# A change to a kernel

A Trainium2 kernel in raw Bass. Each change is traced through the code before it is run; then its result is given, and at the end why.

## The inputs

From the reference program:

~~~python
kernel_name = 'mk_seq_preln_d1_jaxref_r8_93ebb0'
_drawn_inputs = setup_inputs
def setup_inputs(seed: int=0):
    np.random.seed(seed)
    _w = jnp.asarray
    def _L0_attn_setup():
        import jax, jax.numpy as jnp
        import numpy as np
        from jax import lax
        N_EMBD = 128
        N_HEAD = 16
        HEAD_DIM = N_EMBD // N_HEAD
        EPS = 1e-06
        B, T = (4, 256)
        def _feature_map(x):
            return jax.nn.elu(x) + 1.0
        key = jax.random.key(seed)
        ks = jax.random.split(key, 5)
        scale = 1.0 / np.sqrt(N_EMBD)
        return {'x': jax.random.normal(ks[0], (B, T, N_EMBD), jnp.float32), 'W_attn': jax.random.normal(ks[1], (N_EMBD, 3 * N_EMBD), jnp.float32) * scale, 'b_attn': jax.random.normal(ks[2], (3 * N_EMBD,), jnp.float32) * 0.01, 'W_proj': jax.random.normal(ks[3], (N_EMBD, N_EMBD), jnp.float32) * scale, 'b_proj': jax.random.normal(ks[4], (N_EMBD,), jnp.float32) * 0.01}
    _L0_attn_in = _L0_attn_setup()
    def _L0_ffn_setup():
        import jax, jax.numpy as jnp
        import numpy as np
        B, S, D = (4, 256, 128)
        EXP = 4
        H = EXP * D
        E = 8
        TOP_K = 2
        key = jax.random.key(seed)
        ks = jax.random.split(key, 8)
        scale1 = 1.0 / np.sqrt(D)
        scale2 = 1.0 / np.sqrt(H)
        x = jax.random.normal(ks[0], (B, S, D), dtype=jnp.float32)
        W1 = jax.random.uniform(ks[1], (E, D, H), jnp.float32, -scale1, scale1)
        b1 = jax.random.uniform(ks[2], (E, H), jnp.float32, -scale1, scale1)
        W2 = jax.random.uniform(ks[3], (E, H, D), jnp.float32, -scale2, scale2)
        b2 = jax.random.uniform(ks[4], (E, D), jnp.float32, -scale2, scale2)
        Wr = jax.random.uniform(ks[5], (D, E), jnp.float32, -scale1, scale1)
        br = jax.random.uniform(ks[6], (E,), jnp.float32, -scale1, scale1)
        return {'input_emb': x, 'W1': W1, 'b1': b1, 'W2': W2, 'b2': b2, 'Wr': Wr, 'br': br}
    _L0_ffn_in = _L0_ffn_setup()
    _d = {'L0_attn_x': _L0_attn_in['x'], 'L0_attn_W_attn': _L0_attn_in['W_attn'], 'L0_attn_b_attn': _L0_attn_in['b_attn'], 'L0_attn_W_proj': _L0_attn_in['W_proj'], 'L0_attn_b_proj': _L0_attn_in['b_proj'], 'L0_ffn_W1': _L0_ffn_in['W1'], 'L0_ffn_b1': _L0_ffn_in['b1'], 'L0_ffn_W2': _L0_ffn_in['W2'], 'L0_ffn_b2': _L0_ffn_in['b2'], 'L0_ffn_Wr': _L0_ffn_in['Wr'], 'L0_ffn_br': _L0_ffn_in['br']}
    _x0 = _d['L0_attn_x']
    _d['L0_attn_x'] = jax.random.normal(jax.random.fold_in(jax.random.key(seed), 1), (16, 256, 128), dtype=_x0.dtype)
    del _x0
    return _d
def setup_inputs(seed=0):
    import zlib
    import numpy as np
    out = dict(_drawn_inputs(seed))
    spreads = {}
    factors = {'L0_attn_b_attn': 3.594, 'L0_attn_b_proj': 3.761, 'L0_ffn_b1': 3.826, 'L0_ffn_b2': 3.225}
    for name, (base, spread) in spreads.items():
        noise = np.random.default_rng([zlib.crc32(name.encode()), seed]).standard_normal(out[name].shape)
        drawn = base * np.exp(spread * noise) if base else spread * noise
        out[name] = jnp.asarray(drawn.astype(out[name].dtype))
    for name, factor in factors.items():
        out[name] = (out[name] * factor).astype(out[name].dtype)
    return out
~~~

## The kernel

This version passes the check below. Parts that the changes do not touch are left out, as marked.

~~~python
from contextlib import ExitStack
import concourse.bass as bass
from concourse import mybir
F32 = mybir.dt.float32
F16 = mybir.dt.float16
BF16 = mybir.dt.bfloat16
I32 = mybir.dt.int32
ALU = mybir.AluOpType
ACT = mybir.ActivationFunctionType
AX = mybir.AxisListType
def block_kernel(nc, x_d, wqkv_d, bqkv_d, wproj_d, bproj_d, w1_d, b1_d, w2_d, b2_d, wr_d, br_d, out_d):
    P = 128
    SEQS, T, D = x_d.shape
    NT = SEQS * T // P
    U = SEQS
    TPU = T // P
    H, DH = 16, D // 16
    E, _, HID = w1_d.shape
    HC = HID // P
    LN_EPS, DEN_EPS = 1e-5, 1e-6
    LOADS = 4
    TPL = NT // LOADS
    UPL = TPL // TPU
# ... lines 24 to 31 left out
    B_ROWS = 96
    AHEAD = 4
    TOP = 2
    GPB = 2
    SLOTS = GPB * P
# ... lines 37 to 43 stand in the diff
    G_LAST = [G_U0[g] + GROUPS[g] - 1 for g in range(NG)]
    assert sum(GROUPS) == U
    ended_by = {G_LAST[g]: g for g in range(NG)}
    in_group = [g for g in range(NG) for _ in range(GROUPS[g])]
    SCATTERS = 2 * NT
    W_CHUNK = 2
    XG = 4
# ... lines 51 to 59 stand in the diff
        def sem(name):
            return ctx.enter_context(nc.semaphore(name))
        ps = ctx.enter_context(nc.psum_tensor("ps", [P, 8, 512], F32))
        x = sb("x", [P, NT, D])
# ... lines 64 to 71 stand in the diff
        wraw = sb("wraw", [P, 2 * E * HID])
        kvt = sb("kvt", [P, RING, TPU, KVN])
        qk = sb("qk", [P, NT, 2 * D])
        v = sb("v", [P, NT, D])
        work = sb("work", [P, TPU * NPL * D])
# ... lines 77 to 83 stand in the diff
        b1s = sb("b1s", [P, E * HC])
# ... lines 85 to 87 left out
        ident = sb("ident", [P, P])
        tri = sb("tri", [P, P])
        ones = sb("ones", [P, P])
# ... lines 91 to 95 left out
        ints = sb("ints", [P, NT], I32)
        col_i = sb("col_i", [P, 1], I32)
        col = sb("col", [P, 1])
# ... lines 99 to 105 stand in the diff
        shift = sb("shift", [P, 2, NT])
# ... lines 107 to 109 left out
        xsT = sb("xsT", [P, 3, T])
# ... lines 111 to 117 stand in the diff
        prod = sb("prod", [P, TOP, max(GROUPS) * TPU, E])
        pos_f = sb("pos_f", [P, TOP, NT])
        pos_i = sb("pos_i", [P, TOP, NT], I32)
        sc = sb("sc", [P, 24])
        wm = sb("wm", [P, 2, E])
# ... lines 123 to 132 stand in the diff
        w2p = w2[:, :, :, :, :].rearrange("p e c w d -> p (e c) w d")
# ... lines 134 to 137 left out
        def places(region):
            at = [0]
            def place(n, dt=F32):
                words = n if dt in (F32, I32) else n // 2
                at[0] += words
                assert at[0] <= region.shape[1]
                piece = region[:, at[0] - words:at[0]]
# ... lines 145 to 153 stand in the diff
        pre = in_w(2 * HC * SLOTS).rearrange("p (b c n) -> p b c n", b=2, c=HC)
        hh = in_w(2 * HC * SLOTS, F16).rearrange("p (b c n) -> p b c n", b=2, c=HC)
        hl = in_w(2 * HC * SLOTS, F16).rearrange("p (b c n) -> p b c n", b=2, c=HC)
        xg_w = in_w(XG * GPB * ROW).rearrange("p (b n) -> p b n", b=XG)
        xg = xg_w.rearrange("p b (g w) -> p b g w", g=GPB)
# ... lines 159 to 164 left out
        w2_in = sem("w2_in")
# ... lines 166 to 176 stand in the diff
        shift_done = sem("shift_done")
        norm_done = sem("norm_done")
# ... lines 179 to 201 left out
        yT_out = sem("yT_out")
        proj_done = sem("proj_done")
        x2_done = sem("x2_done")
# ... lines 205 to 212 left out
        x2T_out = sem("x2T_out")
        lg_done = sem("lg_done")
        lg_out = sem("lg_out")
        picked_done = sem("picked_done")
        rank_done = sem("rank_done")
        rank_out = sem("rank_out")
# ... lines 219 to 221 left out
        diag_done = sem("diag_done")
        spread_done = sem("spread_done")
        table_done = sem("table_done")
        loaded = [sem(f"loaded{b}") for b in range(XG)]
        yid_done = sem("yid_done")
# ... lines 227 to 230 left out
        hi_done = sem("hi_done")
# ... lines 232 to 238 stand in the diff
        mix_half = sem("mix_half")
# ... lines 240 to 242 left out
        def tiles(t, u):
            return t[:, u * TPU:(u + 1) * TPU]
# ... lines 245 to 248 left out
        def slots_of(g):
            first = G_U0[g] * TPU + g
            return slice(first, first + group_tiles(g) + 1)
        def turns_before(g):
            return sum(2 if n > 2 else 1 for n in GROUPS[:g])
# ... lines 254 to 256 left out
        def _(sp):
            for g in range(LOADS):
                sp.dma_start(x[:, g * TPL:(g + 1) * TPL, :], xv[:, g * TPL:(g + 1) * TPL, :]).then_inc(x_in[g], 16)
# ... lines 260 to 269 stand in the diff
            sp.dma_start(b2p[:, :, :], b2_parts).then_inc(b2_in, 16)
            sp.wait_ge(table_done, 2)
# ... lines 272 to 274 left out
            for n in range(NBLK):
# ... lines 276 to 278 left out
                if n >= XG:
                    sp.wait_ge(turn_done, n - XG + 1)
# ... lines 281 to 288 stand in the diff
            for t in range(0, NT, 2):
                sp.wait_ge(mix_done, t + 2)
                sp.dma_start(ov[:, t:t + 2, :], x[:, t:t + 2, :]).then_inc(out_done, 16)
            sp.wait_ge(out_done, 16 * (NT // 2))
        @block.gpsimd
        def _(pool):
            nc.gpsimd.memset(ident[:], 0.0).then_inc(pchain, 1)
            nc.gpsimd.memset(ones[:], 1.0).then_inc(pchain, 1)
            nc.gpsimd.memset(neghalf[:], -0.5).then_inc(const_done, 1)
            nc.gpsimd.memset(neg1[:], -1.0).then_inc(const_done, 1)
# ... lines 299 to 305 stand in the diff
            nc.gpsimd.affine_select(out=tri[:], in_=ones[:], compare_op=ALU.is_ge, fill=0.0, base=0,
# ... lines 307 to 319 stand in the diff
            nc.gpsimd.iota(ints[:, 0:E], [[1, E]], base=0, channel_multiplier=0).then_inc(late_done, 1)
            nc.gpsimd.iota(col_i[:], [[0, 1]], base=0, channel_multiplier=1).then_inc(late_done, 1)
            pool.wait_ge(late_done, 5)
# ... lines 323 to 328 left out
            nc.gpsimd.tensor_scalar(iota8[:], iota[:], float(-E), None, ALU.add).then_inc(late_done, 1)
            nc.gpsimd.tensor_scalar(base_h[:, :, :], iota[0:1, :].unsqueeze(1).broadcast_to([1, max(GROUPS) * TPU, E]),
                                    float(REGION), None, ALU.mult).then_inc(late_done, 1)
# ... lines 332 to 343 stand in the diff
                if u >= RING:
# ... lines 345 to 360 left out
            def layer_norm_2(g):
                gt = tiles_of(g)
                pool.wait_ge(stats2_done, g + 1)
                nc.gpsimd.tensor_tensor(rstd[:, 1, gt], lnt[:, 4, gt], neghalf[:, gt], ALU.pow).then_inc(rstd2_done, 1)
                pool.wait_ge(rstd2_done, g + 1)
                nc.gpsimd.tensor_tensor(shift[:, 1, gt], lnt[:, 3, gt], rstd[:, 1, gt], ALU.mult).then_inc(shift2_done, 1)
            def scatter_x(n):
# ... lines 368 to 370 left out
                pool.wait_ge(xl_done, t // TPU + 1)
# ... lines 372 to 384 stand in the diff
                if s + 2 < U:
                    kv_products(s + 2)
                if s >= 1:
# ... lines 388 to 424 stand in the diff
                act.wait_ge(shift_done, u // UPL + 1)
                if u >= AHEAD:
                    act.wait_ge(xT_done, u - AHEAD + 1)
                for a in range(TPU):
                    t = u * TPU + a
                    ins = nc.scalar.activation(xn1[:, u % AHEAD, a], x[:, t], ACT.Identity, bias=shift[:, 0, t:t + 1],
                                               scale=rstd[:, 0, t:t + 1])
                ins.then_inc(norm_done, 1)
            def features(u):
# ... lines 434 to 437 left out
                nc.scalar.activation(e_s[:, par].rearrange("p t d -> p (t d)"), ps[:, 2 + par, :], ACT.Exp, bias=neg1[:, :]
# ... lines 439 to 445 stand in the diff
                features(u)
                if u + AHEAD < U:
# ... lines 448 to 459 left out
            def copy_yT(u):
                act.wait_ge(yT_done, u + 1)
                if u >= 2:
                    act.wait_ge(proj_done, u - 1)
                nc.scalar.activation(xT_s[:, u % 2, :], ps[:, 6, 0:T], ACT.Copy).then_inc(yT_out, 1)
            def copy_x2(u):
                act.wait_ge(proj_done, u + 1)
                nc.scalar.activation(tiles(x, u), ps[:, 7, 0:T].rearrange("p (a d) -> p a d", a=TPU), ACT.Copy).then_inc(x2_done, 1)
            def norm_2(g):
                act.wait_ge(shift2_done, g + 1)
                for i in range(GROUPS[g]):
                    u = G_U0[g] + i
                    if u >= 4:
                        act.wait_ge(xl_done, u - 3)
                        act.wait_ge(x2T_done, turns_before(in_group[u - 4] + 1))
                    for a in range(TPU):
                        t = u * TPU + a
                        ins = nc.scalar.activation(xs[:, u % 4, a], x[:, t], ACT.Identity, bias=shift[:, 1, t:t + 1],
                                                   scale=rstd[:, 1, t:t + 1])
                    ins.then_inc(xs_done, 1)
                    act.wait_ge(xs_done, u + 1)
                    nc.scalar.activation(tiles(rows_h, u)[:, :, 0:D], xs[:, u % 4], ACT.Copy).then_inc(xh_done, 1)
            def copy_x2T(g):
                n = min(GROUPS[g], 2) * T
                act.wait_ge(x2T_done, turns_before(g) + 1)
                if g >= 1:
                    act.wait_ge(lg_done, g)
                nc.scalar.activation(xsT[:, 0:2, :].rearrange("p u t -> p (u t)")[:, 0:n], ps[:, 6, 0:n], ACT.Copy).then_inc(x2T_out, 1)
                if GROUPS[g] > 2:
                    act.wait_ge(x2T_done, turns_before(g) + 2)
                    nc.scalar.activation(xsT[:, 2, :], ps[:, 7, 0:T], ACT.Copy).then_inc(x2T_out, 1)
            def copy_logits(g):
                act.wait_ge(lg_done, g + 1)
                nc.scalar.activation(lg[:, tiles_of(g), :], ps[:, 7, 0:group_tiles(g) * E].rearrange("p (t e) -> p t e", e=E),
# ... lines 494 to 515 stand in the diff
                act.wait_ge(turn_done, n + 1)
# ... lines 517 to 523 left out
                nc.scalar.activation(hh[:, n % 2], pre[:, n % 2], ACT.Relu).then_inc(hi_done, 1)
# ... lines 525 to 531 stand in the diff
            copy_turned(1)
# ... lines 533 to 542 left out
        def _(dve):
            count = {"chain": 0}
            def link(ins):
                count["chain"] += 1
                ins.then_inc(chain, 1)
                dve.wait_ge(chain, count["chain"])
            def moments(t0, t1, sign):
# ... lines 550 to 554 left out
                link(nc.vector.scalar_tensor_tensor(out=l[5], in0=l[1], scalar=0.25, in1=l[1], op0=ALU.mult, op1=ALU.mult))
                nc.vector.tensor_scalar(l[3], l[0], 0.5 * sign, None, ALU.mult)
# ... lines 557 to 568 stand in the diff
                nc.vector.tensor_copy(out[0:1], twice(bias_high[0:1, cols])).then_inc(bias_done, 1)
                nc.vector.tensor_copy(out[32:33], twice(bias_mid[32:33, cols])).then_inc(bias_done, 1)
                nc.vector.tensor_tensor(out[64:65], twice(bias_rest[64:65, cols]), twice(bias_mid[64:65, cols]),
# ... lines 572 to 578 stand in the diff
            def group_moments(g):
                dve.wait_ge(bn_done, (g + 1) * TPL)
# ... lines 581 to 676 left out
            def moments_2(g):
                gt = tiles_of(g)
                dve.wait_ge(bn2_done, gt.stop)
                moments(gt.start, gt.stop, -1.0)
                variance(gt.start, gt.stop, 1.0 / X_SCALE ** 2).then_inc(stats2_done, 1)
            def split_low(g):
                for u in range(G_U0[g], G_LAST[g] + 1):
                    dve.wait_ge(xh_done, u + 1)
                    nc.vector.tensor_tensor(tiles(rows_h, u)[:, :, D:2 * D], xs[:, u % 4], tiles(rows_h, u)[:, :, 0:D],
                                            ALU.subtract).then_inc(xl_done, 1)
            def choose(g):
                gt = tiles_of(g)
# ... lines 689 to 706 stand in the diff
                    nc.vector.tensor_reduce(picked[:, mine.stop, :], picked[:, mine, :].rearrange("p t e -> p e t"), AX.X,
                                            ALU.add).then_inc(picked_done, 1)
            def positions(g):
                gt = tiles_of(g)
                n = group_tiles(g)
                dve.wait_ge(rank_done, g + 1)
                rank = ps[:, 7, T:T + n * E].rearrange("p (t e) -> p t e", e=E)
                ins = nc.vector.tensor_tensor(prod[:, :, 0:n, :], hot[:, :, gt, :], rank.unsqueeze(1).broadcast_to([P, TOP, n, E]),
                                              ALU.mult)
                ins.then_inc(rank_out, 1)
# ... lines 717 to 749 stand in the diff
                link(nc.vector.tensor_copy(cnt8[:, 1], ps[:, 6, 0:E]))
                link(nc.vector.tensor_scalar(cnt_i[:, :], cnt8[:, 1], float(SLOTS - 1), None, ALU.add))
# ... lines 752 to 764 left out
                link(nc.vector.scalar_tensor_tensor(out=t1[:, 7:8], in0=t1[:, 1:2], scalar=float(REGION), in1=t1[:, 6:7],
                                                    op0=ALU.mult, op1=ALU.add))
                nc.vector.tensor_scalar(t1[:, 8:9], t1[:, 1:2], float(E - 1), None, ALU.min).then_inc(chain, 1)
# ... lines 768 to 779 stand in the diff
            dve.wait_ge(gexp_done, 1)
            link(nc.vector.tensor_scalar(r1[:, 2, :], r1[:, 4, :], 1.0, None, ALU.add))
# ... lines 782 to 797 left out
            def hidden_low(n):
# ... lines 799 to 801 left out
                nc.vector.scalar_tensor_tensor(out=hl[:, n % 2], in0=pre[:, n % 2], scalar=0.0, in1=hh[:, n % 2],
                                               op0=ALU.max, op1=ALU.subtract).then_inc(lo_done, 1)
# ... lines 804 to 812 stand in the diff
            hidden_pre(0)
            for n in range(NBLK):
# ... lines 815 to 819 left out
            def mix(t):
# ... lines 821 to 825 left out
                nc.vector.scalar_tensor_tensor(out=xt, in0=yg[:, t, 1], scalar=r1[:, 7, t:t + 1], in1=xt,
                                               op0=ALU.mult, op1=ALU.add).then_inc(mix_done, 1)
            for t in range(NT):
# ... lines 829 to 835 stand in the diff
                    pe.wait_ge(xT_out, u - 1)
                for a in range(TPU):
                    ins = nc.tensor.transpose(ps[:, u % 2, a * P:(a + 1) * P], xn1[:, u % AHEAD, a], ident[:, :])
                ins.then_inc(xT_done, 1)
# ... lines 840 to 846 stand in the diff
                if u >= 2:
# ... lines 848 to 853 left out
                for a in range(TPU):
# ... lines 855 to 857 left out
                    ins = nc.tensor.matmul(ps[:, 4 + par, a * D:(a + 1) * D], xT, wqkv[:, 2 * D:3 * D],
# ... lines 859 to 884 left out
            def turn_y(u):
# ... lines 886 to 888 left out
                for a in range(TPU):
                    ins = nc.tensor.transpose(ps[:, 6, a * P:(a + 1) * P], y_s[:, u % 2, a], ident[:, :])
                ins.then_inc(yT_done, 1)
            def proj(u):
# ... lines 893 to 900 stand in the diff
                                           start=False, stop=(a == TPU - 1))
                ins.then_inc(proj_done, 1)
            def turn_x2(g, bank, first, n, spaced):
                for i in range(n):
                    u = first + i
                    pe.wait_ge(xs_done, u + 1)
                    for a in range(TPU):
# ... lines 908 to 942 stand in the diff
                nc.tensor.matmul(o, before_h[:, :], flat(picked[:, mine.start + 1:mine.stop, :]), start=False, stop=False)
                for i in range(n):
                    tail = picked[:, mine.start + i, :].unsqueeze(1).broadcast_to([P, n - i, E])
                    ins = nc.tensor.matmul(ps[:, 7, T + i * E:T + n * E].rearrange("p (t e) -> p t e", e=E), ones_h[:, :], tail,
                                           start=False, stop=(i == n - 1))
                ins.then_inc(rank_done, 1)
            pe.wait_ge(xT_out, U)
            pe.wait_ge(phi_done, U)
# ... lines 951 to 983 stand in the diff
            pe.wait_ge(table_done, 2)
# ... lines 985 to 1065 left out
~~~

## The check

Each version is built for the chip and then run in the instruction-level simulator with its race detector on. The run must end, and the outputs must be finite and agree with the reference within bounds. A version can fail by a data race, a semaphore race, a deadlock, NaN or inf, wrong values, a read of memory that it has not written, or a refusal by the build. The simulator fills memory that was never written with NaN and refuses most reads of bytes that still belong to an earlier tile. The race detector takes semaphore waits and drains, with what follows from them, as order. Queue order serves between TensorE's matmuls and transposes, except in the row-tile case below; on another engine it does not order a compute instruction's write after an earlier compute instruction's read, whatever the distance. It also counts as data races, when nothing orders them, two engines on one PSUM bank and 32-partition quadrant, reads included; two matmuls from different row tiles of one tiling mode into one bank and quadrant; and two Pool instructions in which different Q7 cores both read or both write the same 16 partitions, the cores being counted from each operand's start partition. A wait on an engine's compute instruction covers its earlier compute instructions. Most reads of SBUF or PSUM bytes last written under another tensor's name are refused, padding included.

## Change 1, to the kernel above

~~~diff
--- before.py
+++ after.py
@@ -37,7 +37,7 @@
     NBLK = TOP * NT // GPB + E - 1
     REGION = NT * P
     ROW = D + 2
-    TRASH = TOP * NT * P
+    YROWS = TOP * NT * P
     GROUPS = [3, 3, 3, 2, 2, 2, 1]
     NG = len(GROUPS)
     G_U0 = [sum(GROUPS[:g]) for g in range(NG)]
@@ -51,9 +51,9 @@
     xv = x_d.rearrange("s (a p) d -> p (s a) d", p=P)
     ov = out_d.rearrange("s (a p) d -> p (s a) d", p=P)
     x_rows = nc.dram_tensor("x_rows", [E * REGION + SLOTS, ROW], F32).ap()
-    y_rows = nc.dram_tensor("y_rows", [TRASH + SLOTS + 1, D], F32).ap()
+    y_rows = nc.dram_tensor("y_rows", [YROWS + NBLK * SLOTS + 1, D], F32).ap()
     b2_parts = nc.dram_tensor("b2_parts", [3, E, D], BF16).ap()
-    yv = y_rows[0:TRASH, :].rearrange("(p t c) d -> p t c d", p=P, c=TOP)
+    yv = y_rows[0:YROWS, :].rearrange("(p t c) d -> p t c d", p=P, c=TOP)
     with ExitStack() as ctx:
         def sb(name, shape, dt=F32):
             return ctx.enter_context(nc.sbuf_tensor(name, shape, dt))
@@ -64,8 +64,8 @@
         wqkv = sb("wqkv", [P, 3 * D])
         wproj = sb("wproj", [P, D])
         wr = sb("wr", [P, E])
-        br = sb("br", [1, E])
-        br_s = sb("br_s", [1, E])
+        br = sb("br", [P, E])
+        br_s = sb("br_s", [P, E])
         w1h = sb("w1h", [P, E, HID], F16)
         w1l = sb("w1l", [P, E, HID], F16)
         w2 = sb("w2", [P, E, HC, 2, D], F16)
@@ -77,7 +77,7 @@
         rows = sb("rows", [P, NT, ROW])
         bias_qk = sb("bias_qk", [B_ROWS, TPU, 2 * D], BF16)
         bias_v = sb("bias_v", [B_ROWS, TPU, D], BF16)
-        bias_p = sb("bias_p", [B_ROWS, TPU, D], BF16)
+        bproj = sb("bproj", [P, D])
         ones_b = sb("ones_b", [B_ROWS, P], BF16)
         b1r = sb("b1r", [E * HC, P])
         b1T = sb("b1T", [P, E * HC])
@@ -99,7 +99,13 @@
         iota = sb("iota", [P, E])
         iota8 = sb("iota8", [P, E])
         base_h = sb("base_h", [1, max(GROUPS) * TPU, E], F16)
-        trash = sb("trash", [P, GPB, ROW])
+        empty = sb("empty", [P, GPB, ROW])
+        slot_i = sb("slot_i", [P, NBLK, GPB], I32)
+        slot_f = sb("slot_f", [P, GPB])
+        spare = sb("spare", [P, NBLK, GPB])
+        aside = sb("aside", [P, NBLK, GPB])
+        outside = sb("outside", [P, 2, NBLK, GPB])
+        ytok = sb("ytok", [P, 2, GPB])
         st = sb("st", [P, NT, 6])
         lnt = sb("lnt", [P, 7, NT])
         rstd = sb("rstd", [P, 2, NT])
@@ -111,7 +117,7 @@
         nd = sb("nd", [P, 2, TPU, NPL * H])
         rd = sb("rd", [P, 2, TPU, H])
         lg = sb("lg", [P, NT, E])
-        r8 = sb("r8", [P, 3, NT, E])
+        r8 = sb("r8", [P, 3, max(GROUPS) * TPU, E])
         hot = sb("hot", [P, TOP, NT, E])
         r1 = sb("r1", [P, 8, NT])
         picked = sb("picked", [P, NT + NG + 1, E], F16)
@@ -123,10 +129,10 @@
         cnt8 = sb("cnt8", [P, 2, E])
         cnt_i = sb("cnt_i", [P, E], I32)
         t8 = sb("t8", [P, 4, 2, E])
-        t1 = sb("t1", [P, 12])
-        diag = sb("diag", [P, 3, NBLK])
+        t1 = sb("t1", [P, 16])
+        diag = sb("diag", [P, 5, NBLK])
         table_i = sb("table_i", [P, 2, NBLK], I32)
-        table_f = sb("table_f", [P, NBLK])
+        table_f = sb("table_f", [P, 3, NBLK])
         yid = sb("yid", [P, XG, GPB], I32)
         wf = wraw[:, :].rearrange("p (w n) -> p w n", w=2)
         wf2 = wf[:, 1].rearrange("p (n d) -> p n d", d=D)
@@ -145,9 +151,9 @@
                 return piece if dt == F32 else piece.bitcast(dt)
             return place
         in_xs = places(xs[0:B_ROWS].rearrange("p b t d -> p (b t d)"))
-        bias_in, bias_rest = in_xs(4 * D), in_xs(4 * D)
+        bias_in, bias_rest = in_xs(3 * D), in_xs(3 * D)
         in_xsT = places(xsT[0:B_ROWS].rearrange("p b t -> p (b t)"))
-        bias_high, bias_mid = in_xsT(4 * D, BF16), in_xsT(4 * D, BF16)
+        bias_high, bias_mid = in_xsT(3 * D, BF16), in_xsT(3 * D, BF16)
         in_hot = places(hot[0:E].rearrange("p c t e -> p (c t e)"))
         b2r, b2s, b2f = in_hot(D), in_hot(D), in_hot(D)
         in_w = places(wraw[:, :])
@@ -166,11 +172,12 @@
         small_in = [sem(f"small_in{g}") for g in range(7)]
         const_done = sem("const_done")
         late_done = sem("late_done")
-        trash_done = sem("trash_done")
-        trash_out = sem("trash_out")
+        empty_done = sem("empty_done")
+        empty_out = sem("empty_out")
         pchain = sem("pchain")
         chain = sem("chain")
         bias_done = sem("bias_done")
+        xb_done = sem("xb_done")
         bn_done = sem("bn_done")
         stats_done = sem("stats_done")
         rstd_done = sem("rstd_done")
@@ -232,7 +239,7 @@
         lo_done = sem("lo_done")
         down_done = sem("down_done")
         y_out = sem("y_out")
-        y_scattered = [sem(f"y_scattered{b}") for b in range(2)]
+        y_scattered = [sem(f"y_scattered{b}") for b in range(XG)]
         y_in = [sem(f"y_in{g}") for g in range(LOADS)]
         gap_done = sem("gap_done")
         gexp_done = sem("gexp_done")
@@ -260,10 +267,10 @@
             sp.dma_start(wf[:, 0, :].rearrange("p (e h) -> p e h", e=E), w1_d.rearrange("e d h -> d e h")).then_inc(w1_in, 16)
             sp.dma_start(wf[:, 1, :].rearrange("p (e c d) -> p e c d", e=E, c=HC),
                          w2_d.rearrange("e (c p) d -> p e c d", p=P)).then_inc(w2_in, 16)
-            sp.wait_ge(trash_done, 4)
+            sp.wait_ge(empty_done, 1)
             for e in range(E + 1):
                 sp.dma_start(x_rows[e * REGION:e * REGION + SLOTS, :].rearrange("(p g) w -> p g w", g=GPB),
-                             trash[:, :, :]).then_inc(trash_out, 16)
+                             empty[:, :, :]).then_inc(empty_out, 16)
             sp.wait_ge(b2_done, 1)
             sp.dma_start(b2_parts.rearrange("r e d -> e r d"), b2hml[:, :, :]).then_inc(b2_in, 16)
             sp.wait_ge(b2_in, 16)
@@ -281,8 +288,8 @@
                     sp.wait_ge(yid_done, n - XG + 1)
                 sp.dma_start(xg_w[:, b, :], x_rows[bass.ds(row, SLOTS), :].rearrange("(p g) w -> p (g w)", g=GPB)
                              ).then_inc(loaded[b], 16)
-            for b in range(2):
-                sp.wait_ge(y_scattered[b], 16 * GPB * len(range(b, NBLK, 2)))
+            for b in range(XG):
+                sp.wait_ge(y_scattered[b], 16 * GPB * len(range(b, NBLK, XG)))
             for g in range(LOADS):
                 gt = slice(g * TPL, (g + 1) * TPL)
                 sp.dma_start(yg[:, gt], yv[:, gt]).then_inc(y_in[g], 16)
@@ -299,7 +306,6 @@
             nc.gpsimd.memset(ones_b[:], 1.0).then_inc(const_done, 1)
             nc.gpsimd.memset(bias_qk[:], 0.0).then_inc(const_done, 1)
             nc.gpsimd.memset(bias_v[:], 0.0).then_inc(const_done, 1)
-            nc.gpsimd.memset(bias_p[:], 0.0).then_inc(const_done, 1)
             pool.wait_ge(pchain, 2)
             nc.gpsimd.affine_select(out=ident[:], in_=ident[:], compare_op=ALU.not_equal, fill=1.0, base=0,
                                     pattern=[[-1, P]], channel_multiplier=1).then_inc(const_done, 1)
@@ -307,13 +313,14 @@
                                     pattern=[[1, P]], channel_multiplier=-1).then_inc(const_done, 1)
             def layer_norm_1(g):
                 gt = slice(g * TPL, (g + 1) * TPL)
-                pool.wait_ge(const_done, 8)
+                pool.wait_ge(const_done, 7)
                 pool.wait_ge(stats_done, g + 1)
                 nc.gpsimd.tensor_tensor(rstd[:, 0, gt], lnt[:, 4, gt], neghalf[:, gt], ALU.pow).then_inc(rstd_done, 1)
                 pool.wait_ge(rstd_done, g + 1)
                 nc.gpsimd.tensor_tensor(shift[:, 0, gt], lnt[:, 3, gt], rstd[:, 0, gt], ALU.mult).then_inc(shift_done, 1)
-            for g in range(LOADS):
-                layer_norm_1(g)
+            layer_norm_1(0)
+            layer_norm_1(1)
+            nc.gpsimd.memset(empty[:, :, :], 0.0).then_inc(empty_done, 1)
             nc.gpsimd.memset(ones3[:], 1.0).then_inc(late_done, 1)
             nc.gpsimd.memset(ones_h[:], 1.0).then_inc(late_done, 1)
             nc.gpsimd.memset(picked[:, 0, :], 0.0).then_inc(late_done, 1)
@@ -332,12 +339,21 @@
             nc.gpsimd.iota(ints[:, :], [[TOP, NT]], base=0, channel_multiplier=TOP * NT).then_inc(late_done, 1)
             pool.wait_ge(late_done, 12)
             nc.gpsimd.tensor_copy(rows[:, :, D], ints[:, :]).then_inc(late_done, 1)
-            nc.gpsimd.memset(trash[:, :, :], 0.0).then_inc(trash_done, 1)
-            pool.wait_ge(trash_done, 1)
-            nc.gpsimd.memset(trash[:, :, D + 1], float(-E)).then_inc(trash_done, 1)
-            for g in range(GPB):
-                nc.gpsimd.tensor_scalar(trash[:, g, D:D + 1], col[:, :], float(GPB), float(TRASH + g), ALU.mult, ALU.add
-                                        ).then_inc(trash_done, 1)
+            nc.gpsimd.iota(slot_i[:, :, :], [[SLOTS, NBLK], [1, GPB]], base=0, channel_multiplier=GPB).then_inc(late_done, 1)
+            pool.wait_ge(late_done, 14)
+            nc.gpsimd.tensor_copy(slot_f[:, :], slot_i[:, 0, :]).then_inc(late_done, 1)
+            nc.gpsimd.tensor_scalar(spare[:, :, :], slot_i[:, :, :], float(YROWS), None, ALU.add).then_inc(late_done, 1)
+            def add_bproj(g):
+                gt = slice(g * TPL, (g + 1) * TPL)
+                pool.wait_ge(small_in[1], 16)
+                pool.wait_ge(norm_done, (g + 1) * UPL)
+                nc.gpsimd.tensor_tensor(x[:, gt], x[:, gt], bproj[:, :].unsqueeze(1).broadcast_to([P, TPL, D]),
+                                        ALU.add).then_inc(xb_done, 1)
+            layer_norm_1(2)
+            add_bproj(0)
+            layer_norm_1(3)
+            for g in range(1, LOADS):
+                add_bproj(g)
             def kv_products(u):
                 pool.wait_ge(phi_done, u + 1)
                 pool.wait_ge(v_done, u + 1)
@@ -372,13 +388,13 @@
                 nc.gpsimd.indirect_dma_start(out=x_rows, out_offset=bass.IndirectOffsetOnAxis(ap=pos_i[:, c, t:t + 1], axis=0),
                                              in_=rows[:, t, :], in_offset=None).then_inc(x_scattered[c], 16)
             def scatters_at(s):
-                ready = [n for n in range(SCATTERS) if G_LAST[in_group[n // TOP // TPU]] + 3 <= s]
+                ready = [n for n in range(SCATTERS) if G_LAST[in_group[n // TOP // TPU]] + 5 <= s]
                 return len(ready)
             kv_products(0)
             kv_products(1)
             pool.wait_ge(wmax_done, 3)
             nc.gpsimd.partition_all_reduce(sc[:, 4:7], sc[:, 0:3], P, bass.bass_isa.ReduceOp.max).then_inc(wall_done, 1)
-            pool.wait_ge(trash_out, 16 * (E + 1))
+            pool.wait_ge(empty_out, 16 * (E + 1))
             sent, low = 0, 0
             for s in range(U):
                 pool.wait_ge(step_done, s)
@@ -388,37 +404,36 @@
                     for n in range(low, min(low + 4, 2 * E)):
                         weights_low(n)
                     low = min(low + 4, 2 * E)
-                if s - 1 in ended_by:
-                    layer_norm_2(ended_by[s - 1])
+                if s - 2 in ended_by:
+                    layer_norm_2(ended_by[s - 2])
                 more = min(scatters_at(s), sent + (4 if s + 2 < U else 8))
                 for n in range(sent, more):
                     scatter_x(n)
                 sent = more
-            first = SCATTERS - TOP * TPU * (GROUPS[-1] + GROUPS[-2])
-            for n in range(sent, first + 2):
+            layer_norm_2(NG - 2)
+            first = SCATTERS - TOP * TPU * sum(GROUPS[-3:])
+            for n in range(sent, first):
                 scatter_x(n)
             layer_norm_2(NG - 1)
-            for n in range(first + 2, SCATTERS):
+            for n in range(first, SCATTERS):
                 scatter_x(n)
             def scatter_y(n):
                 pool.wait_ge(y_out, n + 1)
                 pool.wait_ge(yid_done, n + 1)
-                if n >= 1:
-                    pool.wait_ge(y_scattered[(n - 1) % 2], 16 * GPB * ((n - 1) // 2 + 1))
                 for g in range(GPB):
                     nc.gpsimd.indirect_dma_start(out=y_rows, in_=ysb[:, n % XG, g], in_offset=None,
                                                  out_offset=bass.IndirectOffsetOnAxis(ap=yid[:, n % XG, g:g + 1], axis=0)
-                                                 ).then_inc(y_scattered[n % 2], 16)
+                                                 ).then_inc(y_scattered[n % XG], 16)
             for n in range(NBLK):
                 scatter_y(n)
         @block.scalar
         def _(act):
-            act.dma_start(bias_in[:, 0:3 * D], bqkv_d.partition_broadcast(B_ROWS)).then_inc(small_in[0], 16)
-            act.dma_start(bias_in[:, 3 * D:4 * D], bproj_d.partition_broadcast(B_ROWS)).then_inc(small_in[0], 16)
+            act.dma_start(bias_in[:, :], bqkv_d.partition_broadcast(B_ROWS)).then_inc(small_in[0], 16)
             act.dma_start(wqkv[:, :], wqkv_d).then_inc(wq_in, 16)
+            act.dma_start(bproj[:, :], bproj_d.partition_broadcast(P)).then_inc(small_in[1], 16)
             act.dma_start(wproj[:, :], wproj_d).then_inc(small_in[2], 16)
             act.dma_start(wr[:, :], wr_d).then_inc(small_in[3], 16)
-            act.dma_start(br[:, :], br_d.partition_broadcast(1)).then_inc(small_in[4], 16)
+            act.dma_start(br[:, :], br_d.partition_broadcast(P)).then_inc(small_in[4], 16)
             act.dma_start(b1r[:, :], b1_d.rearrange("e (c p) -> (e c) p", p=P)).then_inc(small_in[5], 16)
             act.dma_start(b2r[:, :], b2_d).then_inc(small_in[6], 16)
             def norm(u):
@@ -439,7 +454,7 @@
                                      ).then_inc(exp_done, 1)
                 nc.scalar.activation(tiles(v, u), ps[:, 4 + par, 0:T].rearrange("p (a d) -> p a d", a=TPU), ACT.Copy
                                      ).then_inc(v_done, 1)
-            act.wait_ge(const_done, 8)
+            act.wait_ge(const_done, 7)
             for u in range(AHEAD):
                 norm(u)
             for u in range(U):
@@ -494,22 +509,22 @@
                                      ACT.Copy).then_inc(lg_out, 1)
             act.wait_ge(scale_done, 1)
             nc.scalar.activation(b1s[:], b1T[:], ACT.Copy, scale=sc[:, 17:18]).then_inc(b1s_done, 1)
-            for s in range(U + 2):
-                g = ended_by.get(s - 2)
-                if s == U:
-                    copy_x2(U - 1)
-                if g is not None:
-                    norm_2(g)
-                    copy_x2T(g)
+            for s in range(U):
+                if s - 3 in ended_by:
+                    copy_x2T(ended_by[s - 3])
                 if s < E // W_CHUNK:
                     for e in range(s * W_CHUNK, (s + 1) * W_CHUNK):
                         cast_weights(e)
-                if g is not None:
-                    copy_logits(g)
-                if s < U:
-                    copy_yT(s)
-                if s < U - 1:
-                    copy_x2(s)
+                if s - 3 in ended_by:
+                    copy_logits(ended_by[s - 3])
+                copy_yT(s)
+                copy_x2(s)
+                if s - 2 in ended_by:
+                    norm_2(ended_by[s - 2])
+            for g in (NG - 2, NG - 1):
+                norm_2(g)
+                copy_x2T(g)
+                copy_logits(g)
             act.wait_ge(gap_done, 1)
             nc.scalar.activation(r1[:, 4, :], r1[:, 3, :], ACT.Exp, scale=1.0 / X_SCALE).then_inc(gexp_done, 1)
             def copy_turned(n):
@@ -525,7 +540,7 @@
             def copy_y(n):
                 act.wait_ge(down_done, n + 1)
                 if n >= XG:
-                    act.wait_ge(y_scattered[n % 2], 16 * GPB * ((n - XG) // 2 + 1))
+                    act.wait_ge(y_scattered[n % XG], 16 * GPB * ((n - XG) // XG + 1))
                 nc.scalar.activation(ysb[:, n % XG], ps[:, 6 + n % 2, 0:GPB * D].rearrange("p (g d) -> p g d", g=GPB),
                                      ACT.Copy).then_inc(y_out, 1)
             copy_turned(0)
@@ -557,12 +572,12 @@
                 link(nc.vector.scalar_tensor_tensor(out=l[6], in0=l[2], scalar=1.0 / D, in1=l[5], op0=ALU.mult, op1=ALU.add))
             def variance(t0, t1, scale):
                 return nc.vector.tensor_scalar(lnt[:, 4, t0:t1], lnt[:, 6, t0:t1], LN_EPS, scale, ALU.add, ALU.mult)
-            dve.wait_ge(small_in[0], 32)
+            dve.wait_ge(small_in[0], 16)
             link(nc.vector.tensor_scalar(bias_in[:, 0:2 * D], bias_in[:, 0:2 * D], 1.0, None, ALU.add))
             link(nc.vector.tensor_copy(bias_high[:, :], bias_in[:, :]))
             link(nc.vector.tensor_tensor(bias_rest[:, :], bias_in[:, :], bias_high[:, :], ALU.subtract))
             link(nc.vector.tensor_copy(bias_mid[:, :], bias_rest[:, :]))
-            dve.wait_ge(const_done, 8)
+            dve.wait_ge(const_done, 7)
             def bias_pieces(out, cols):
                 n = cols.stop - cols.start
                 twice = lambda a: a.unsqueeze(1).broadcast_to([1, TPU, n])
@@ -572,7 +587,6 @@
                                         ALU.subtract).then_inc(bias_done, 1)
             bias_pieces(bias_qk, slice(0, 2 * D))
             bias_pieces(bias_v, slice(2 * D, 3 * D))
-            bias_pieces(bias_p, slice(3 * D, 4 * D))
             def stats(t0, t1):
                 for t in range(t0, t1):
                     nc.vector.bn_stats(st[:, t, :], x[:, t, :]).then_inc(bn_done, 1)
@@ -689,18 +703,19 @@
                 n = group_tiles(g)
                 over_e = lambda a: a.unsqueeze(2).broadcast_to([P, n, E])
                 iota_t = iota8[:, :].unsqueeze(1).broadcast_to([P, n, E])
-                scratch = r8[:, 0, gt, :]
+                scratch = r8[:, 0, 0:n, :]
                 def top(values, best, where, onehot):
                     link(nc.vector.tensor_reduce(best, values, AX.X, ALU.max))
                     link(nc.vector.tensor_tensor(scratch, values, over_e(best), ALU.is_equal))
-                    link(nc.vector.tensor_tensor(r8[:, 2, gt, :], iota_t, scratch, ALU.mult))
-                    link(nc.vector.tensor_reduce(where, r8[:, 2, gt, :], AX.X, ALU.min))
+                    link(nc.vector.tensor_tensor(r8[:, 2, 0:n, :], iota_t, scratch, ALU.mult))
+                    link(nc.vector.tensor_reduce(where, r8[:, 2, 0:n, :], AX.X, ALU.min))
                     link(nc.vector.tensor_tensor(onehot, iota_t, over_e(where), ALU.is_equal))
                 dve.wait_ge(lg_out, g + 1)
+                link(nc.vector.tensor_tensor(lg[:, gt, :], lg[:, gt, :], br_s[:, :].unsqueeze(1).broadcast_to([P, n, E]), ALU.add))
                 top(lg[:, gt, :], r1[:, 0, gt], rows[:, gt, D + 1], hot[:, 0, gt, :])
-                link(nc.vector.scalar_tensor_tensor(out=r8[:, 1, gt, :], in0=hot[:, 0, gt, :], scalar=-3.4e38, in1=lg[:, gt, :],
+                link(nc.vector.scalar_tensor_tensor(out=r8[:, 1, 0:n, :], in0=hot[:, 0, gt, :], scalar=-3.4e38, in1=lg[:, gt, :],
                                                     op0=ALU.mult, op1=ALU.add))
-                top(r8[:, 1, gt, :], r1[:, 1, gt], r1[:, 6, gt], hot[:, 1, gt, :])
+                top(r8[:, 1, 0:n, :], r1[:, 1, gt], r1[:, 6, gt], hot[:, 1, gt, :])
                 mine = slots_of(g)
                 link(nc.vector.tensor_tensor(picked[:, mine.start + 1:mine.stop, :], hot[:, 0, gt, :], hot[:, 1, gt, :], ALU.add))
                 with nc.allow_low_precision(reason="counts of at most 32 tiles, exact in fp16"):
@@ -717,33 +732,34 @@
                 dve.wait_ge(rank_out, g + 1)
                 link(nc.vector.tensor_reduce(pos_f[:, :, gt], prod[:, :, 0:n, :], AX.X, ALU.add))
                 nc.vector.tensor_copy(pos_i[:, :, gt], pos_f[:, :, gt]).then_inc(pos_done, 1)
-            dve.wait_ge(late_done, 13)
+            dve.wait_ge(late_done, 16)
             for s in range(U):
                 for a in range(TPU):
                     multiply(s, a)
                 if s >= 1:
                     statistics(s - 1)
-                if s - 1 in ended_by:
-                    moments_2(ended_by[s - 1])
                 reduce(s, 0)
-                if s - 3 in ended_by:
-                    positions(ended_by[s - 3])
                 reduce(s, 1)
                 quotient(s)
                 if s == 0:
                     scales()
-                if s - 2 in ended_by:
-                    split_low(ended_by[s - 2])
-                    choose(ended_by[s - 2])
+                if s - 5 in ended_by:
+                    positions(ended_by[s - 5])
+                if s - 1 in ended_by:
+                    moments_2(ended_by[s - 1])
+                if s - 3 in ended_by:
+                    split_low(ended_by[s - 3])
+                if s - 4 in ended_by:
+                    choose(ended_by[s - 4])
                 dve.sem_inc(step_done, 1)
-            split_low(NG - 2)
-            choose(NG - 2)
-            positions(NG - 2)
+            choose(NG - 3)
             statistics(U - 1)
             moments_2(NG - 1)
-            split_low(NG - 1)
-            choose(NG - 1)
-            positions(NG - 1)
+            positions(NG - 3)
+            for g in (NG - 2, NG - 1):
+                split_low(g)
+                choose(g)
+                positions(g)
             def block_table():
                 full, ends, sums, mine = t8[:, 0, 0], t8[:, 1, 0], cnt8, t8[:, 2]
                 dve.wait_ge(cnt_done, 1)
@@ -768,12 +784,26 @@
                 link(nc.vector.tensor_scalar(t1[:, 9:10], t1[:, 1:2], float(-E), None, ALU.add))
                 count["chain"] += 1
                 dve.wait_ge(chain, count["chain"])
-                for i in range(3):
+                nc.vector.scalar_tensor_tensor(out=t1[:, 10:11], in0=t1[:, 4:5], scalar=float(SLOTS), in1=t1[:, 6:7],
+                                               op0=ALU.mult, op1=ALU.subtract).then_inc(chain, 1)
+                link(nc.vector.tensor_tensor(t1[:, 11:12], t1[:, 3:4], t1[:, 6:7], ALU.subtract))
+                count["chain"] += 1
+                dve.wait_ge(chain, count["chain"])
+                for i in range(5):
                     nc.vector.tensor_scalar(diag[:, i, :], ident[:, 0:NBLK], t1[:, 7 + i:8 + i], None, ALU.mult).then_inc(diag_done, 1)
                 dve.wait_ge(spread_done, 1)
-                spread = ps[:, 6, 0:3 * NBLK].rearrange("p (i n) -> p i n", i=3)
+                spread = ps[:, 6, 0:5 * NBLK].rearrange("p (i n) -> p i n", i=5)
                 nc.vector.tensor_copy(table_i[:, :, :], spread[:, 0:2, :]).then_inc(table_done, 1)
-                nc.vector.tensor_copy(table_f[:, :], spread[:, 2, :]).then_inc(table_done, 1)
+                nc.vector.tensor_copy(table_f[:, :, :], spread[:, 2:5, :]).then_inc(table_done, 1)
+                dve.wait_ge(table_done, 2)
+                over_n = slot_f[:, :].unsqueeze(1).broadcast_to([P, NBLK, GPB])
+                over_g = lambda i: table_f[:, i, :].unsqueeze(2).broadcast_to([P, NBLK, GPB])
+                nc.vector.tensor_tensor(outside[:, 0], over_n, over_g(1), ALU.is_lt).then_inc(chain, 1)
+                nc.vector.tensor_tensor(outside[:, 1], over_n, over_g(2), ALU.is_ge).then_inc(chain, 1)
+                count["chain"] += 2
+                dve.wait_ge(chain, count["chain"])
+                link(nc.vector.tensor_tensor(outside[:, 0], outside[:, 0], outside[:, 1], ALU.max))
+                link(nc.vector.tensor_tensor(aside[:, :, :], outside[:, 0], spare[:, :, :], ALU.mult))
             block_table()
             dve.wait_ge(table_done, 2)
             nc.vector.tensor_tensor(r1[:, 3, :], r1[:, 1, :], r1[:, 0, :], ALU.subtract).then_inc(gap_done, 1)
@@ -804,9 +834,10 @@
             def y_rows_of(n):
                 dve.wait_ge(loaded[n % XG], 16 * (n // XG + 1))
                 if n >= XG:
-                    dve.wait_ge(y_scattered[n % 2], 16 * GPB * ((n - XG) // 2 + 1))
-                nc.vector.scalar_tensor_tensor(out=yid[:, n % XG, :], in0=xg[:, n % XG, :, D + 1], scalar=table_f[:, n:n + 1],
-                                               in1=xg[:, n % XG, :, D], op0=ALU.not_equal, op1=ALU.add).then_inc(yid_done, 1)
+                    dve.wait_ge(y_scattered[n % XG], 16 * GPB * ((n - XG) // XG + 1))
+                link(nc.vector.scalar_tensor_tensor(out=ytok[:, n % 2, :], in0=xg[:, n % XG, :, D + 1], scalar=table_f[:, 0, n:n + 1],
+                                                    in1=xg[:, n % XG, :, D], op0=ALU.not_equal, op1=ALU.add))
+                nc.vector.tensor_tensor(yid[:, n % XG, :], ytok[:, n % 2, :], aside[:, n, :], ALU.max).then_inc(yid_done, 1)
             dve.wait_ge(b1s_done, 1)
             y_rows_of(0)
             y_rows_of(1)
@@ -829,7 +860,7 @@
                 mix(t)
         @block.tensor
         def _(pe):
-            pe.wait_ge(const_done, 8)
+            pe.wait_ge(const_done, 7)
             def turn_x(u):
                 pe.wait_ge(norm_done, u + 1)
                 if u >= 2:
@@ -840,7 +871,7 @@
             turn_x(0)
             turn_x(1)
             pe.wait_ge(wq_in, 16)
-            pe.wait_ge(bias_done, 9)
+            pe.wait_ge(bias_done, 6)
             def qkv(u):
                 par = u % 2
                 pe.wait_ge(xT_out, u + 1)
@@ -893,8 +924,7 @@
                 if u >= 1:
                     pe.wait_ge(x2_done, u)
                 o = ps[:, 7, 0:T]
-                nc.tensor.matmul(o, ones_b[:, :], bias_p[:, :, :].rearrange("p a d -> p (a d)"), start=True, stop=False)
-                nc.tensor.matmul(o, ident[:, :], tiles(x, u).rearrange("p a d -> p (a d)"), start=False, stop=False)
+                nc.tensor.matmul(o, ident[:, :], tiles(x, u).rearrange("p a d -> p (a d)"), start=True, stop=False)
                 pe.wait_ge(yT_out, u + 1)
                 for a in range(TPU):
                     ins = nc.tensor.matmul(ps[:, 7, a * P:(a + 1) * P], xT_s[:, u % 2, a * P:(a + 1) * P], wproj[:, :],
@@ -908,35 +938,33 @@
                         at = (i * TPU + a) * P
                         ins = nc.tensor.transpose(ps[:, bank, at:at + P], xs[:, u % 4, a], ident[:, :])
                 ins.then_inc(x2T_done, 1)
+            def ranked_by(s):
+                return len([g for g in range(NG) if G_LAST[g] + 5 <= s]) if s < U else NG - 3 if s == U else NG - 2
             def turn_group(g):
-                pe.wait_ge(yT_out, min(G_LAST[g] + 2, U))
+                pe.wait_ge(yT_out, min(G_LAST[g] + 3, U))
                 turn_x2(g, 6, G_U0[g], min(GROUPS[g], 2), 0)
                 if GROUPS[g] > 2:
-                    pe.wait_ge(x2_done, min(G_LAST[g] + 2, U))
-                    if g >= 1:
-                        pe.wait_ge(rank_out, g)
+                    pe.wait_ge(x2_done, min(G_LAST[g] + 3, U))
+                    if ranked_by(G_LAST[g] + 3):
+                        pe.wait_ge(rank_out, ranked_by(G_LAST[g] + 3))
                     turn_x2(g, 7, G_U0[g] + 2, 1, 0)
             def logits(g):
                 pe.wait_ge(x2T_out, turns_before(g + 1))
-                pe.wait_ge(x2_done, min(G_LAST[g] + 2, U))
-                if g >= 1:
-                    pe.wait_ge(rank_out, g)
+                pe.wait_ge(x2_done, min(G_LAST[g] + 3, U))
+                if ranked_by(G_LAST[g] + 3):
+                    pe.wait_ge(rank_out, ranked_by(G_LAST[g] + 3))
                 pe.wait_ge(small_in[3], 16)
                 for i in range(group_tiles(g)):
                     o = ps[:, 7, i * E:(i + 1) * E]
                     at = i % TPU * P
-                    nc.tensor.matmul(o, ones[0:1, :], br_s[:, :], start=True, stop=False)
-                    ins = nc.tensor.matmul(o, xsT[:, i // TPU, at:at + P], wr[:, :], start=False, stop=True)
+                    ins = nc.tensor.matmul(o, xsT[:, i // TPU, at:at + P], wr[:, :], start=True, stop=True)
                 ins.then_inc(lg_done, 1)
             def ranks(g):
                 n = group_tiles(g)
                 mine = slots_of(g)
                 pe.wait_ge(picked_done, g + 1)
                 pe.wait_ge(lg_out, g + 1)
-                if g < NG - 2:
-                    pe.wait_ge(x2_done, G_LAST[g] + 3)
-                elif g == NG - 2:
-                    pe.wait_ge(x2_done, U)
+                pe.wait_ge(x2_done, min(G_LAST[g] + 5, U))
                 o = ps[:, 7, T:T + n * E]
                 flat = lambda t: t.rearrange("p t e -> p (t e)")
                 nc.tensor.matmul(o, ones_h[0:1, :], flat(base_h[:, 0:n, :]), start=True, stop=False)
@@ -951,33 +979,36 @@
             pe.wait_ge(v_done, U)
             pe.wait_ge(b1T_out, 1)
             pe.wait_ge(small_in[2], 16)
+            pe.wait_ge(xb_done, LOADS)
             prefix(0, 0)
             prefix(0, 1)
             for s in range(U):
                 if s + 1 < U:
                     prefix(s + 1, 0)
+                if s - 5 in ended_by:
+                    ranks(ended_by[s - 5])
                 if s - 3 in ended_by:
-                    ranks(ended_by[s - 3])
-                if s - 2 in ended_by:
-                    turn_group(ended_by[s - 2])
+                    turn_group(ended_by[s - 3])
                 if s + 1 < U:
                     prefix(s + 1, 1)
-                if s - 2 in ended_by:
-                    logits(ended_by[s - 2])
-                    pe.wait_ge(lg_out, ended_by[s - 2] + 1)
-                    pe.wait_ge(x2T_out, turns_before(ended_by[s - 2] + 1))
                 if s - 3 in ended_by:
-                    pe.wait_ge(rank_out, ended_by[s - 3] + 1)
+                    logits(ended_by[s - 3])
+                    pe.wait_ge(lg_out, ended_by[s - 3] + 1)
+                    pe.wait_ge(x2T_out, turns_before(ended_by[s - 3] + 1))
+                if s - 5 in ended_by:
+                    pe.wait_ge(rank_out, ended_by[s - 5] + 1)
                 turn_y(s)
                 proj(s)
+            ranks(NG - 3)
             for g in (NG - 2, NG - 1):
+                pe.wait_ge(rank_out, g)
                 turn_group(g)
                 logits(g)
                 ranks(g)
             pe.wait_ge(picked_done, NG)
             nc.tensor.matmul(ps[:, 6, 0:E], ones_h[:, :], picked[:, NT + NG, :], start=True, stop=True).then_inc(cnt_done, 1)
-            pe.wait_ge(diag_done, 3)
-            nc.tensor.matmul(ps[:, 6, 0:3 * NBLK], ones[:, :], diag[:, :, :].rearrange("p i n -> p (i n)"),
+            pe.wait_ge(diag_done, 5)
+            nc.tensor.matmul(ps[:, 6, 0:5 * NBLK], ones[:, :], diag[:, :, :].rearrange("p i n -> p (i n)"),
                              start=True, stop=True).then_inc(spread_done, 1)
             pe.wait_ge(wlo_done, 2 * E)
             pe.wait_ge(b2_in, 32)
~~~

### Trace

1. Hunks in order.
 - `TRASH` becomes `YROWS`, and `y_rows` gains one spare row per slot of each block.
 - `br` and `br_s` grow to P partitions. `bias_p` goes and `bproj` arrives.
 - `trash` becomes the zeroed `empty`. New buffers: `slot_i`, `slot_f`, `spare`, `aside`, `outside`, `ytok`.
 - `r8` shrinks to one group. `t1`, `diag` and `table_f` widen. The bias scratch goes from 4D to 3D.
 - Semaphores: `empty_done`, `empty_out` and `xb_done` are new, and `y_scattered` has four entries.
 - Pool: `const_done` 7, `layer_norm_1` split up, `add_bproj`, two later offsets, no wait between y scatters.
 - ACT, DVE and PE: the second-phase stages move later. Bias matmuls leave `proj` and `logits`, and the table carries five columns.

2. Constants. NT=32, U=16, TPU=2, NBLK=32+7=39, SLOTS=256, YROWS=8192. `spare` peaks at 8192+38*256+255=18175, and `y_rows` has 8192+9984+1=18177 rows, so it is in bounds. SBUF: `r8` gives back 2496 bytes and the new and widened small tiles take about 2.2 KiB. `bproj` equals the old `bias_p` in bytes.

3. Early counts. `const_done` gets neghalf, neg1, ones_b, bias_qk, bias_v, ident, tri = 7, and every printed wait says 7. `bias_done` is two calls of three = 6. `small_in[0]` has one DMA, 16. `late_done` was 13 after the `rows` copy. The iota makes 14, which Pool waits for, and `slot_f` and `spare` make 16, which DVE waits for. All agree.

4. Does `add_bproj` overwrite x too soon? It waits for `norm_done` at (g+1)*4, hence for ACT's reads of the group. Those followed `shift_done`, which followed `stats_done`, so the `bn_stats` reads are covered. PE reads x in `proj` after `pe.wait_ge(xb_done, LOADS)`, and ACT's `copy_x2` write follows `proj_done`. `bproj` is loaded under `small_in[1]`, which Pool waits for.

5. Can Pool hang there? `add_bproj(3)` needs 16 norms, and norms 12 to 15 need `shift_done` 4, which `layer_norm_1(3)` gives before `add_bproj(1)`. `add_bproj(0)` needs only norms 0 to 3. The printed feature lines write the full-size `v` and need no `kv_products`. There is no cycle in what is printed.

6. `proj`: the identity matmul now has `start=True` over all 256 columns, and both halves accumulate with `start=False` after it. In `logits`, each column slice is a one-matmul group. Nothing is left accumulating on stale bits.

7. `br_s` is now read by DVE on all partitions. Its writer is in the left-out lines, so whether it covers all P cannot be read. Ordering: `lg_out` comes from ACT after its `scale_done` wait, which covers earlier DVE writes if `br_s` is among them.

8. Second-phase coverage, with G_LAST = 2,5,8,10,12,14,15.
 - ACT `norm_2` at s=4,7,10,12,14 gives g0 to 4, and 5 and 6 follow the loop. The copies at s=5,8,11,13,15 give g0 to 4, then 5 and 6.
 - DVE moments at 3,6,9,11,13,15 give g0 to 5, then 6. `split_low` at 5,8,11,13,15 gives g0 to 4. `choose` at 6,9,12,14 gives g0 to 3, then 4. `positions` at 7,10,13,15 gives g0 to 3, then 4. Groups 5 and 6 close the list.
 - PE ranks at 7,10,13,15, then g4, 5 and 6. Each group is handled once and in order.

9. Bank 7 at s=13. `ranks(2)` waits for `x2_done` 13, which is `copy_x2(12)`, and for `picked_done` 3 from DVE step 12. DVE then reads the ranks. `logits(3)` waits for `ranked_by(13)`=3, so it comes after `positions(2)`. At s=8 the group's third sequence waits for 1 and `ranks(0)` was at 7. At s=15 the count is 4. After the loop `ranks(4)` is followed by `rank_out` 5, then 6. ACT and DVE reads of bank 7 stay apart, since `logits` and `proj` follow `rank_out`.

10. Bank 6: `turn_group` waits for `yT_out` = s, i.e. `copy_yT(s-1)`, and `turn_y` waits for `x2T_out`. The count matmul comes after `copy_x2T(6)`, and the spread comes after the diagonals. The spread's 195 columns fit.

11. Cycle check. ACT step 7 `norm_2(1)` needs Pool step 7 `layer_norm_2(1)`, which stands before the scatters. Pool's scatters at s=7 need `positions(0)` at DVE step 7, which needs PE `ranks(0)`, which needs `choose(0)` at step 6 and `copy_x2(6)` at ACT step 6. The `xs` reuse at g=3 (u=10) needs group 2 split and turned at 11, and ACT is at 12. After the loop `layer_norm_2(5)` needs stats from DVE step 15, and `layer_norm_2(6)` needs DVE past `choose(4)`, fed by ACT step 15. Pool has sent 4,8,...,28,36,44, and `first`=64-20=44 matches. No cycle.

12. Smaller `r8`: `0:n` has at most 6 tiles, and every write and read is linked before reuse.

13. Table. `t1` columns 7 to 11 feed `diag` 0 to 4. The added chain pattern makes two increments and waits for both. Columns 3, 4 and 6 are computed in left-out lines. Column 7's formula makes column 6 the offset within the region. If 3 is the count and 4 the block's index, a slot is outside when below 4*SLOTS-6 or at or above 3-6. That drops repeated and empty rows.

14. Unordered y scatters: can two blocks hit one row? Valid slots are then unique across blocks, and aside rows are 8192+n*256+slot, unique too. The `max` picks the aside row because a token row is at most 8191. Empty rows give 0 or 1 before the max, and finite zeros in the FFN.

15. Slots. `y_scattered[n % 4]` at 32*((n-4)//4+1): n=4 waits for 32, n=38 waits for 32*9=288, i.e. block 34. Scatter n on that semaphore needs `y_out` n+1, which is after that wait, so increments of different blocks do not mix. Final waits are 10,10,10,9 blocks. `ytok[n%2]` is rewritten at n+2, and the chain wait at n+1 covers the read made by `yid` n.

16. Weighing: every printed order closes. The riskiest new access is the y scatters in flight together, closed by `aside` with the `ALU.max`. What remains open is the unseen extent of the `br_s` write and the meaning of `t1` columns 3 and 4. A pass is forecast.

Verdict before the run: it passes the check (chance of passing: 80 in 100).

### Result

The version passed the check. It also gave the right result on a Trainium2 chip.

## Why change 1 passed

A near version failed with a semaphore race:

~~~text
SemaphoreRace: Pool (I-1060) increments semaphore 187:y_scattered0 from 32 to 48 and is not ordered after DVE (I-3146)'s wait for it >= 32, which can be met by Pool (I-1044) (incremented it to 16), Pool (I-1047) (incremented it to 32) and also by Pool (I-1047) (incremented it to 32) and this update: on hardware the wait may pass after either.
~~~

From that version to this one:

~~~diff
--- before.py
+++ after.py
@@ -240,5 +240,5 @@
         down_done = sem("down_done")
         y_out = sem("y_out")
-        y_scattered = [sem(f"y_scattered{b}") for b in range(2)]
+        y_scattered = [sem(f"y_scattered{b}") for b in range(XG)]
         y_in = [sem(f"y_in{g}") for g in range(LOADS)]
         gap_done = sem("gap_done")
@@ -289,6 +289,6 @@
                 sp.dma_start(xg_w[:, b, :], x_rows[bass.ds(row, SLOTS), :].rearrange("(p g) w -> p (g w)", g=GPB)
                              ).then_inc(loaded[b], 16)
-            for b in range(2):
-                sp.wait_ge(y_scattered[b], 16 * GPB * len(range(b, NBLK, 2)))
+            for b in range(XG):
+                sp.wait_ge(y_scattered[b], 16 * GPB * len(range(b, NBLK, XG)))
             for g in range(LOADS):
                 gt = slice(g * TPL, (g + 1) * TPL)
@@ -424,5 +424,5 @@
                     nc.gpsimd.indirect_dma_start(out=y_rows, in_=ysb[:, n % XG, g], in_offset=None,
                                                  out_offset=bass.IndirectOffsetOnAxis(ap=yid[:, n % XG, g:g + 1], axis=0)
-                                                 ).then_inc(y_scattered[n % 2], 16)
+                                                 ).then_inc(y_scattered[n % XG], 16)
             for n in range(NBLK):
                 scatter_y(n)
@@ -541,5 +541,5 @@
                 act.wait_ge(down_done, n + 1)
                 if n >= XG:
-                    act.wait_ge(y_scattered[n % 2], 16 * GPB * ((n - XG) // 2 + 1))
+                    act.wait_ge(y_scattered[n % XG], 16 * GPB * ((n - XG) // XG + 1))
                 nc.scalar.activation(ysb[:, n % XG], ps[:, 6 + n % 2, 0:GPB * D].rearrange("p (g d) -> p g d", g=GPB),
                                      ACT.Copy).then_inc(y_out, 1)
@@ -835,5 +835,5 @@
                 dve.wait_ge(loaded[n % XG], 16 * (n // XG + 1))
                 if n >= XG:
-                    dve.wait_ge(y_scattered[n % 2], 16 * GPB * ((n - XG) // 2 + 1))
+                    dve.wait_ge(y_scattered[n % XG], 16 * GPB * ((n - XG) // XG + 1))
                 link(nc.vector.scalar_tensor_tensor(out=ytok[:, n % 2, :], in0=xg[:, n % XG, :, D + 1], scalar=table_f[:, 0, n:n + 1],
                                                     in1=xg[:, n % XG, :, D], op0=ALU.not_equal, op1=ALU.add))
~~~

Dropping the wait between y scatters lets several blocks' DMAs be in flight together. The place most easily broken is therefore the completion count that `copy_y` and `y_rows_of` wait for.

In the near version blocks 0 and 2 shared `y_scattered0`. DVE's wait for `>= 32`, likely `y_rows_of(4)`, was meant for block 0's two scatters. Pool I-1060, likely block 2's first scatter, could raise the count from 32 to 48 with nothing ordering it after that wait or after the increments that the wait counted. The message states the rule: the wait can be met by different increments. The DMA page agrees that DMAs in flight on one semaphore can fill each other's count. The earlier kernel also had two semaphores. There, the removed wait for block n-1 in `scatter_y` finished block 0 before block 2 was issued.

Here `.then_inc(y_scattered[n % XG], 16)` puts blocks n and n-4 on one semaphore. Scatter n waits for `yid_done` n+1, which follows DVE's wait for block n-4, and for `y_out` n+1, which follows ACT's. So block 4 cannot add to the count before both waits for 32 have passed. The destinations are kept apart by `aside` and `ALU.max`, which send empty or repeated slots to rows of their own.

The trace in hindsight. The forecast was right. Step 15 decided it: block 4 waits for 32, block 38 for 32*9=288, and the last totals are 10, 10, 10 and 9 blocks. It names only `y_out`, which closes ACT's wait. DVE's wait, the one in the message, is closed by `yid_done`, which the step does not cite for it. Steps 7 and 13 rested on left-out lines: the extent of the `br_s` write and the meaning of `t1` columns 3 and 4. The pass and the right chip result settle that both serve for these inputs.

To carry over. When a wait that serialised DMAs is removed, check for each completion semaphore that the next DMA to increment it is issued only after every engine's wait on the earlier count, or after the increments which that wait counts. Matching totals do not show this.
